# A change to a kernel

A Trainium2 kernel in raw Bass. Each change is traced through the code before it is run; then its result is given, and at the end why.

## The inputs

From the reference program:

~~~python
kernel_name = 'mk_conv_seq_d2_conv_nchw1024_d26d3c'
~~~

The reference program's inputs, by name, type and shape:

~~~text
x: float32 [2, 1024, 64, 64]
L0_conv_w1: float32 [256, 1024, 1, 1]
L0_conv_g1: float32 [256]
L0_conv_b1: float32 [256]
L0_conv_m1: float32 [256]
L0_conv_v1: float32 [256]
L0_conv_w_off: float32 [18, 256, 3, 3]
L0_conv_b_off: float32 [18]
L0_conv_w2: float32 [256, 256, 3, 3]
L0_conv_g2: float32 [256]
L0_conv_b2: float32 [256]
L0_conv_m2: float32 [256]
L0_conv_v2: float32 [256]
L0_conv_w3: float32 [1024, 256, 1, 1]
L0_conv_g3: float32 [1024]
L0_conv_b3: float32 [1024]
L0_conv_m3: float32 [1024]
L0_conv_v3: float32 [1024]
L1_conv_Wt: float32 [512, 1024]
L1_conv_Wp: float32 [512, 1024]
L1_conv_Wg: float32 [512, 1024]
L1_conv_Wz: float32 [1024, 512]
L1_conv_gn_w: float32 [1024]
L1_conv_gn_b: float32 [1024]
~~~

## The kernel

This version passes the check below. Parts that the changes do not touch are left out, as marked.

~~~python
import concourse.bass as bass
from concourse import mybir
import math
fp32 = mybir.dt.float32
f32r = mybir.dt.float32r
i32 = mybir.dt.int32
ALU = mybir.AluOpType
ACT = mybir.ActivationFunctionType
AX = mybir.AxisListType
IMGS, CIN, CMID, SIDE, CP = 2, 1024, 256, 64, 512
PIX = SIDE * SIDE
NPX = 512
CHUNKS = PIX // NPX
ALLC = IMGS * CHUNKS
ROWS = NPX // SIDE
TILES = NPX // 128
KIN, KMID, KCP = CIN // 128, CMID // 128, CP // 128
TAPS = 9
NOFF = 2 * TAPS
# ... lines 20 to 22 left out
VC = TAPS * CMID
VGROUPS = [(j * 512, min(VC, j * 512 + 512)) for j in range(5)]
HALF = PIX // 256
WIDE = (TAPS, 7)
GAMMA = 0.0001
ALPHA2 = [(math.sqrt((2.0 * GAMMA) ** o / math.factorial(o) * math.exp(-2.0 * GAMMA))) ** 2 for o in range(3)]
PAIRS = IMGS * PIX // 256
UNITS = PAIRS * TAPS
PADS = sum((7 if w else 0) + (3 if w < TAPS else 0) for w in WIDE)
GD = 3
GROUPS = 3 * KCP
# ... lines 34 to 37 left out
def tap(u):
    return ORDER[u % TAPS]
def gathers(u):
    return 1 if tap(u) < WIDE[u // TAPS // (PAIRS // IMGS)] else 2
# ... lines 42 to 48 left out
def gather_count(u, i):
    return sum(gathers(v) for v in range(u + 1) if slot_of(v, i) == slot_of(u, i))
ALONE = 4
def shared(p):
    return p >= ALONE
def prod_count(u):
    return u + 1 - ALONE * TAPS
def corner(u, c):
    return 2 + (c if gathers(u) == 1 else (0, 2, 1, 3)[c])
def f_points():
# ... lines 59 to 65 stand in the diff
def p_points(start):
    ends, n = [], start
# ... lines 68 to 74 stand in the diff
P_ENDS = p_points(F_ENDS[-1])
ENDS = F_ENDS + P_ENDS
def sums_due(k):
    return [p for p in range(PAIRS) for e in [next(i for i, n in enumerate(ENDS) if n >= TAPS * p + TAPS)] if e + (2 if e < len(F_ENDS) - 2 else 1) == k]
TAB_OPS = 22
def adds_by(x):
    return max(0, min(64, 3 * (x - 3) // 2, x + 4))
def at_least(eng, sem, value):
    if value > 0:
        eng.wait_ge(sem, value)
def product(nc, out, wh, wl, xh, xl, first, last):
    nc.tensor.matmul(out, wh, xh, start=first, stop=False)
# ... lines 87 to 91 left out
        self.at = 8320
    def put(self, name, shape, dt=fp32, at=None):
        size = 4
        for n in shape[1:]:
            size *= n
        if at is None:
            at = self.at
            self.at += (size + 31) // 32 * 32
        return self.nc.alloc_sbuf_tensor_at(name, shape, dt, offset=at)
    def region(self, size):
        at = self.at
        self.at += size
        return at
def program(nc, d):
    m = Memory(nc)
    KB = 1024
    G_AT = m.region(24 * KB)
    G = [[m.put(f"g{i}_{j}", [128, 4, CMID], at=G_AT + 4 * KB * (2 * j + i)) for j in range(GD)] for i in range(2)]
    A_AT = m.region(8 * KB)
    A = m.put("a", [128, 4, CMID], at=A_AT)
    G[0].append(m.put("g0_3", [128, 4, CMID], at=A_AT + 4 * KB))
    AO_AT = m.region(2 * KB)
    AO = m.put("ao", [128, 2, CMID], at=AO_AT)
    TBL = [m.put(f"tbl{i}", [128, 2, TAPS, 6]) for i in range(3)]
# ... lines 116 to 127 left out
    R1 = m.region(16 * KB)
    W1H, W1L = (m.put(n, [128, KIN * CMID], f32r, at=R1 + i * 8 * KB) for i, n in enumerate(("w1h", "w1l")))
    R2 = m.region(36 * KB)
    XIN = [m.put(f"xin{i}", [128, 2, NPX], at=R2 + 4 * KB * i) for i in range(XR)]
    XH = [m.put(f"xh{i}", [128, 2, NPX], f32r, at=R2 + 4 * KB * (XR + i)) for i in range(XR)]
    XL = [m.put(f"xl{i}", [128, 2, NPX], f32r, at=R2 + 4 * KB * (2 * XR + i)) for i in range(XR)]
    R3 = m.region(54 * KB)
    W2H, W2L = (m.put(n, [128, KMID, VC], f32r, at=R3 + i * 18 * KB) for i, n in enumerate(("w2h", "w2l")))
    VB = [m.put(f"vb{i}", [128, TAPS, CMID], at=R3 + 36 * KB + 9 * KB * i) for i in range(2)]
    R5 = m.region(30 * KB)
    O1H = [m.put(f"o1h{i}", [128, KMID, ROWS + 2, SIDE], f32r, at=R5 + 5 * KB * i) for i in range(3)]
    O1L = [m.put(f"o1l{i}", [128, KMID, ROWS + 2, SIDE], f32r, at=R5 + 5 * KB * (3 + i)) for i in range(3)]
# ... lines 140 to 144 left out
    BASE = m.put("base", [128, 2 * HALF, NOFF])
    BOFF = m.put("boff", [128, HALF, NOFF])
    BASEI = m.put("basei", [128, IMGS, HALF, TAPS])
    OFFS = m.put("offs", [128, HALF, NOFF])
    POS, FLF, GTT = (m.put(n, [128, HALF, NOFF]) for n in ("pos", "flf", "gtt"))
    FLI = m.put("fli", [128, HALF, NOFF], i32)
    TAB = m.put("tab", [128, HALF, TAPS, 6])
    W1R = m.put("w1r", [128, KIN * CMID], at=G_AT)
    W2R = m.put("w2r", [128, KMID, VC], at=G_AT + 8 * KB)
    W3H, W3L = (m.put(n, [128, KMID, CIN], f32r, at=R1 + i * 8 * KB) for i, n in enumerate(("w3h", "w3l")))
    XF = m.put("xf", [128, KIN, NPX], at=R2)
    wl_at = [R2 + 16 * KB, R2 + 24 * KB] + [R3 + 8 * KB * i for i in range(6)] + [R5 + 40 * KB, R5 + 48 * KB, None, R5 + 60 * KB + 128]
    WLH = [m.put(f"wlh{i}", [128, KIN, 128], f32r, at=R2 + 32 * KB if at is None else at) for i, at in enumerate(wl_at)]
    WLL = [m.put(f"wll{i}", [128, KIN, 128], f32r, at=R5 + 56 * KB if at is None else at + 4 * KB) for i, at in enumerate(wl_at)]
    TS = m.put("ts", [128, NPX], at=R3 + 48 * KB)
    GS = m.put("gs", [128, NPX], at=R3 + 50 * KB)
    ACL = m.put("acl", [128, 2, CMID], at=R3 + 52 * KB)
    X1H, X1L = (m.put(n, [128, KIN, NPX], f32r, at=R5 + 16 * KB * i) for i, n in enumerate(("x1h", "x1l")))
    O2H, O2L = (m.put(n, [128, KMID, NPX], f32r, at=R5 + 32 * KB + 4 * KB * i) for i, n in enumerate(("o2h", "o2l")))
    STAGE_AT = [R5 + 68 * KB + 128, R5 + 60 * KB + 128, R5 + 64 * KB + 128]
    STAGE = [m.put(f"stage{i}", [128, 1024], at=at) for i, at in enumerate(STAGE_AT)]
# ... lines 166 to 171 stand in the diff
    YH, YL = (m.put(n, [128, KCP, NPX], f32r, at=R2 + 8 * KB * i) for i, n in enumerate(("yh", "yl")))
    UB = [m.put(f"ub{i}", [128, NPX], at=R5 + 32 * KB + 2 * KB * i) for i in range(2)]
    z_at = [at + 2 * KB * i for g in range(GROUPS) for at in (wl_at[g] or R2 + 32 * KB, wl_at[g] + 4 * KB if wl_at[g] else R5 + 56 * KB) for i in range(2)]
    z_at += [R5 + 2 * KB * i for i in range(16)] + [R5 + 36 * KB, R5 + 38 * KB, R3 + 48 * KB, R3 + 50 * KB, R3 + 52 * KB, AO_AT, STAGE_AT[0]]
    Z = [m.put(f"z{i}", [128, NPX], at=at) for i, at in enumerate(z_at)]
    ZST = m.put("zst", [128, CHUNKS * KIN, 6], at=STAGE_AT[0] + 2 * KB)
    XT = XB + [m.put(f"xt{i}", [128, 2, NPX], at=at + 4 * KB * (i % 4)) for i, at in enumerate([R1] * 4 + [G_AT] * 4 + [R2] * 4)]
    BANK = [nc.alloc_psum_tensor(f"bank{i}", [128, NPX], fp32) for i in range(8)]
    ACC = BANK[0:2]
    RING = [BANK[i] for i in (2, 3, 4, 7)]
# ... lines 182 to 191 left out
    def sem(name):
        used.append(nc.alloc_semaphore(name))
        return used[-1]
    def sems(name, n):
        return [sem(f"{name}{i}") for i in range(n)]
    w1_in, w2_in = sems("w1_in", 4), sems("w2_in", len(VGROUPS))
    wo_in, bn_in, tabc_in, cst_in = (sem(n) for n in ("wo_in", "bn_in", "tabc_in", "cst_in"))
    eps_set, std_done, bn_chain = sem("eps_set"), sem("std_done"), sem("bn_chain")
    bi_step = sem("bi_step")
    pad_set, zero_set, pad_out = sem("pad_set"), sem("zero_set"), sem("pad_out")
    w1h_done, w1l_done, woh_done, wol_done, w2h_done, w2l_done = (sem(n) for n in ("w1h_done", "w1l_done", "woh_done", "wol_done", "w2h_done", "w2l_done"))
    x_in, xh_done, xl_done, x_used = sems("x_in", XR), sem("xh_done"), sem("xl_done"), sem("x_used")
# ... lines 204 to 214 stand in the diff
    gs_done, pg_done, ppg_done, ts_done, t_out = sem("gs_done"), sem("pg_done"), sem("ppg_done"), sem("ts_done"), sem("t_out")
    sums_set, tot_done, totp_done, coef_done = sem("sums_set"), sem("tot_done"), sem("totp_done"), sem("coef_done")
    t_in, u_done, u2_done, yh_done, yl_done = sem("t_in"), sem("u_done"), sem("u2_done"), sem("yh_done"), sem("yl_done")
    z_done, z_ev, y_used, stat_done, ag_done = sem("z_done"), sem("z_ev"), sem("y_used"), sem("stat_done"), sem("ag_done")
    dev_done = sem("dev_done")
    mu_done, var_done, fin_chain, fstd_done, fin_ready = sem("mu_done"), sem("var_done"), sem("fin_chain"), sem("fstd_done"), sem("fin_ready")
    xb_in, sum_done, o_done, out_done = sems("xb_in", len(XT)), sem("sum_done"), sem("o_done"), sems("out_done", 8)
    x_v = d["x"].rearrange("i (k p) n -> i p k n", p=128)
    out_v = d["out"].rearrange("i (k p) n -> i p k n", p=128)
    def stores(img):
        return 2 if WIDE[img] in (0, TAPS) and WIDE[img] else 3 if WIDE[img] else 1
    def vb_count(tiles, b):
        return 16 * sum(stores(i // (CHUNKS * TILES)) for i in range(b, tiles, 2))
# ... lines 228 to 233 left out
    def stage_slot(w):
        return w % 3 if w < 2 + GROUPS - 1 else 0
# ... lines 236 to 243 left out
    def weight_view(w, w3, wl, wz):
        if w < 2:
            return w3[:, w, :]
        if w < 2 + GROUPS:
            return wl[w - 2][:].rearrange("p k c -> p (k c)")
        at = 2 * (w - 2 - GROUPS)
# ... lines 250 to 254 left out
    with nc.Block() as block:
        @block.sync
        def _(sp):
            def load_x(i):
                s, q = divmod(i, 4)
                at_least(sp, xl_done, i - XR + 1)
                sp.dma_start(XIN[i % XR][:], x_v[s // CHUNKS][:, 2 * q:2 * q + 2, s % CHUNKS * NPX:(s % CHUNKS + 1) * NPX]).then_inc(x_in[i % XR], 16)
            def store_v(s, t):
                tile = TILES * s + t
# ... lines 264 to 266 left out
                sp.wait_ge(v_ev, 5 * (tile + 1))
                if w:
                    wide = d["vwide"][img]
                    for dy in range(2):
                        row = HEAD - SIDE * dy
                        dst = wide[row:row + w * PIX].rearrange("(t r) c -> r t c", r=PIX)[px:px + 128, :, CMID * dy:CMID * dy + CMID]
                        sp.dma_start(dst, VB[b][:, 0:w, :]).then_inc(vb_out[b], 16)
                if w < TAPS:
                    dst = d["vone"][img][HEAD:HEAD + (TAPS - w) * PIX].rearrange("(t r) c -> r t c", r=PIX)[px:px + 128]
                    sp.dma_start(dst, VB[b][:, w:TAPS, :]).then_inc(vb_out[b], 16)
            def stage(w):
                if stage_user(w) is not None:
                    sp.wait_ge(wl_done, stage_user(w) + 1)
                src = d["w3"][:, w * CIN:(w + 1) * CIN] if w < 2 else d["wl1"][:, (w - 2) * 1024:(w - 1) * 1024] if w < 2 + GROUPS else \
                    d["wz"][:, (w - 2 - GROUPS) * 1024:(w - 1 - GROUPS) * 1024]
                sp.dma_start(STAGE[stage_slot(w)][:], src).then_inc(st_in[stage_slot(w)], 16)
            for q in range(4):
                cols = slice(512 * q, 512 * q + 512)
                sp.dma_start(W1R[:, cols], d["w1"][:, cols]).then_inc(w1_in[q], 16)
                if q < XR:
                    load_x(q)
            for dst, src in ((BN1, "bn1"), (BN2, "bn2"), (BN3, "bn3")):
                sp.dma_start(dst[:], d[src]).then_inc(bn_in, 16)
            for i in range(XR, 2 * XR):
                load_x(i)
            for j, (lo, hi) in enumerate(VGROUPS):
                if j == 2:
                    load_x(2 * XR)
                sp.dma_start(W2R[:, :, lo:hi], d["w2"][:, :, lo:hi]).then_inc(w2_in[j], 16)
            for dst, src in ((WO, "woff"), (SEL, "sel")):
                sp.dma_start(dst[:], d[src]).then_inc(wo_in, 16)
            for dst, src in ((BASE, "base"), (BOFF, "boff"), (BASEI, "basei")):
                sp.dma_start(dst[:], d[src]).then_inc(tabc_in, 16)
            for dst, src in ((IDENT, "ident"), (ONES, "ones"), (GN, "gn")):
                sp.dma_start(dst[:], d[src]).then_inc(cst_in, 16)
            def table(i):
                img, h = divmod(i, 2)
                sp.wait_ge(tab_done, i + 1)
                sp.dma_start(d["tbl"][img][:, HALF * h:HALF * h + HALF], TAB[:]).then_inc(tab_out, 16)
            def load_xf(n, h):
                if n == 0:
                    sp.wait_ge(x_used, 4 * ALLC)
                else:
                    sp.wait_ge(x1l_done, KIN * (n - 1) + 4 * h + 4)
                    sp.wait_ge(x1_out[h], 16 * n)
                src = x_v[n // CHUNKS][:, 4 * h:4 * h + 4, n % CHUNKS * NPX:(n % CHUNKS + 1) * NPX]
                sp.dma_start(XF[:, 4 * h:4 * h + 4, :], src).then_inc(xf_in[h], 16)
            for s in range(ALLC + 1):
# ... lines 315 to 319 left out
                if s == ALLC - 1:
                    for p in range(2):
                        sp.wait_ge(ao_out, 16 * (p + 1))
                        sp.dma_start(ACL0[:, 2 * p:2 * p + 2, :], d["acc"][p]).then_inc(acl0_in[p], 16)
                    for w in range(2):
                        stage(w)
# ... lines 326 to 328 left out
                if s:
                    for t in range(TILES):
                        store_v(s - 1, t)
                        if t == 0 and 4 * s + 2 * XR + 3 < 4 * ALLC:
                            load_x(4 * s + 2 * XR + 3)
                        if s == ALLC and t == 0:
                            sp.wait_ge(tr_done, TILES)
                            stage(2)
                        if s == ALLC and t:
                            stage(2 + t)
                        if s == ALLC and t == 3:
                            stage(6)
# ... lines 341 to 368 stand in the diff
                at_least(sp, sum_done, 2 * x1_before(j))
                sp.dma_start(XT[slot][:], d["x1"][j // 4][:, 2 * (j % 4):2 * (j % 4) + 2, :]).then_inc(xb_in[slot], 16)
            def store_out(i):
                n, k = i // KIN % CHUNKS, i % KIN
                sp.wait_ge(o_done, i + 1)
                at_least(sp, out_done[i % 8], 16 * (i // 8))
                sp.dma_start(out_v[i // (KIN * CHUNKS)][:, k, n * NPX:(n + 1) * NPX], Z[i % ZRING][:]).then_inc(out_done[i % 8], 16)
            for h in range(2):
                sp.wait_ge(x1_out[h], 16 * ALLC)
            for j in range(len(XB)):
# ... lines 379 to 383 left out
            sp.wait_ge(z_done, IMGS * ZT)
# ... lines 385 to 391 left out
            for b in range(8):
                sp.wait_ge(out_done[b], 16 * IMGS * ZT // 8)
        @block.gpsimd
        def _(pool):
            nc.gpsimd.memset(AO[:], 0.0).then_inc(pad_set, 1)
            def pads():
                pool.wait_ge(pad_set, 1)
                for img in range(IMGS):
                    w = WIDE[img]
                    if w:
                        t, end = d["vwide"][img], w * PIX + HEAD
                        for dst in (t[0:HEAD, 0:CMID], t[0:HEAD - SIDE, CMID:2 * CMID], t[end:end + 96, 0:CMID], t[end + 96:end + FOOT, 0:CMID],
                                    t[end - SIDE:end, CMID:2 * CMID], t[end:end + 96, CMID:2 * CMID], t[end + 96:end + FOOT, CMID:2 * CMID]):
                            pool.dma_start(dst, AO[0:dst.shape[0], 0, :]).then_inc(pad_out, 16)
                    if w < TAPS:
                        t, end = d["vone"][img], (TAPS - w) * PIX + HEAD
                        for dst in (t[0:HEAD], t[end:end + 96], t[end + 96:end + FOOT]):
# ... lines 409 to 415 stand in the diff
            pads()
            for u in range(UNITS):
                p, t = divmod(u, TAPS)
                img = p // (PAIRS // IMGS)
                if u == 0:
                    for b in range(2):
                        pool.wait_ge(vb_out[b], vb_count(TILES * CHUNKS, b))
                    pool.wait_ge(pad_out, 16 * PADS)
                    load_tbl(0)
                    load_tbl(1)
                if p == PAIRS // IMGS and t == 0:
                    for b in range(2):
                        pool.wait_ge(vb_out[b], vb_count(TILES * ALLC, b))
                if t == 0:
                    pool.wait_ge(tbl_in[p % 3], 16 * (p // 3 + 1))
                for i in (1, 0):
                    g, slot = g_in[i][slot_of(u, i)], G[i][slot_of(u, i)]
                    if u == WIDER_FROM + GD:
                        pool.wait_ge(wl_done, 2 + GROUPS)
# ... lines 435 to 447 left out
            pool.wait_ge(g_used[0], UNITS)
# ... lines 449 to 452 left out
        @block.scalar
        def _(act):
            def gather(u):
                p, t = divmod(u, TAPS)
                if t == 0:
                    act.wait_ge(tbl_in[p % 3], 16 * (p // 3 + 1))
                slot = G[1][slot_of(u, 1)]
                act.wait_ge(g_in[1][slot_of(u, 1)], 16 * gather_count(u, 1))
                for c in range(4):
# ... lines 462 to 467 stand in the diff
                    act.dma_start(d["acc"][p], AO[:]).then_inc(ao_out, 16)
            def split_high(w):
                act.wait_ge(st_in[stage_slot(w)], 16 * stage_count(w))
                if w == 0:
                    act.wait_ge(x_used, 4 * ALLC)
                if w == 4:
                    act.wait_ge(v_done, 5 * TILES * ALLC)
                if w == 8:
                    for b in range(2):
# ... lines 477 to 483 stand in the diff
                    act.wait_ge(w3_done, KIN * ALLC)
                nc.scalar.activation(weight_high(w), STAGE[stage_slot(w)][:], ACT.Copy).then_inc(wh_done, 1)
            def x_high(i):
                act.wait_ge(x_in[i % XR], 16 * (i // XR + 1))
                at_least(act, x_used, i - XR + 1)
                nc.scalar.activation(XH[i % XR][:], XIN[i % XR][:], ACT.Copy).then_inc(xh_done, 1)
            def o1(s):
                r, rp = s % 3, (s - 1) % 3
                act.wait_ge(x_used, 4 * s + 4)
# ... lines 493 to 505 left out
            def v_evict(s, t):
                tile = TILES * s + t
# ... lines 508 to 511 left out
            def o2(n):
                if n == 0:
                    act.wait_ge(yp_done, ALLC - 2)
                if n == 1:
                    act.wait_ge(op_done, ALLC)
                act.wait_ge(tr_done, TILES * (n + 1))
# ... lines 518 to 546 left out
            for s in range(ALLC + 2):
                for i in range(4 * s + XR, 4 * s + XR + 3):
                    if i < 4 * ALLC:
                        x_high(i)
                if s == 0:
                    act.wait_ge(bn_chain, 9)
                if s == ALLC:
                    for w in range(2):
                        split_high(w)
                if s < ALLC:
                    o1(s)
                back, tiles = 2 <= s, 1 <= s <= ALLC
                store_sums(7 * s)
                if tiles:
                    v_evict(s - 1, 0)
                if s == ALLC:
                    o2(0)
                if s == 0:
                    w2_high(0)
                    w2_high(1)
                if 4 * s + XR + 3 < 4 * ALLC:
                    x_high(4 * s + XR + 3)
                if s == 0:
                    for j in range(2, len(VGROUPS)):
                        w2_high(j)
                    act.wait_ge(wo_in, 32)
                    act.wait_ge(zero_set, 1)
                    nc.scalar.activation(WOA[:, :, 0:54], WO[:], ACT.Copy)
                    nc.scalar.activation(WOB[:, :, 0:54], WO[:], ACT.Copy).then_inc(woh_done, 1)
                store_sums(7 * s + 1)
                if tiles:
                    v_evict(s - 1, 1)
                store_sums(7 * s + 2)
                if back:
                    act.wait_ge(yp_done, s - 1)
                    at_least(act, op_done, s - 2)
                    nc.scalar.activation(Y[1][:], YP[0:OFFM, :].rearrange("p (r c) -> p r c", c=SIDE), ACT.Copy).then_inc(y_done, 1)
                if s == ALLC + 1:
                    split_high(3)
                store_sums(7 * s + 3)
                store_sums(7 * s + 4)
                if tiles:
                    v_evict(s - 1, 2)
                if s >= ALLC:
                    x1_pair(0, 2 * (s - ALLC))
                store_sums(7 * s + 5)
                if tiles:
                    v_evict(s - 1, 3)
                if s >= ALLC:
# ... lines 596 to 601 stand in the diff
                    act.wait_ge(k_done, (KIN - 1) * (n - 1) + k + 1)
                elif n:
                    act.wait_ge(mm_done, GROUPS * n)
                elif k == 0:
                    act.wait_ge(w3_done, KIN)
                    act.wait_ge(yp_done, ALLC)
                    act.wait_ge(v_done, 5 * TILES * ALLC)
                act.wait_ge(x1_done, KIN * n + k + 1)
                nc.scalar.activation(X1H[:, k, :], XF[:, k, :], ACT.Copy).then_inc(x1h_done, 1)
            def g_evict(j):
                act.wait_ge(mm_done, 3 * j + 1)
                at_least(act, ppg_done, j)
                if j == 0:
                    for b in range(2):
                        act.wait_ge(vb_out[b], vb_count(TILES * ALLC, b))
# ... lines 617 to 625 left out
            def p_gather(c, q, first):
                i = GROUPS * c + q
                at = P_ENDS[i - 1] if i else F_ENDS[-1]
                for u in range(at, min(at + 1, P_ENDS[i])) if first else range(at + 1, P_ENDS[i]):
                    if shared(u // TAPS):
                        gather(u)
# ... lines 632 to 639 left out
                if zc == 0 and k == 0:
                    for h in range(2):
                        act.wait_ge(x1_out[h], 16 * ALLC)
                    act.wait_ge(x1l_done, KIN * ALLC)
                if zc and k < KCP - 1:
                    act.wait_ge(y_used, (KCP - 1) * (zc - 1) + k + 1)
                elif zc:
                    act.wait_ge(z_done, KIN * zc)
                nc.scalar.activation(YH[:, k, :], TB[:, k, :], ACT.Identity, bias=COEF[zc // CHUNKS][:, 0:1]).then_inc(yh_done, 1)
            for k in range(KIN):
# ... lines 650 to 656 stand in the diff
                for q in range(10):
                    if n < ALLC and q == 4:
                        o2(n)
                    p_gather(c, q, True)
                    if q % 3 == 0 and KCP * c + q // 3:
# ... lines 662 to 670 stand in the diff
                    p_gather(c, q, False)
                    if q % 3 == 0 and KCP * c + q // 3:
                        store_t(KCP * c + q // 3 - 1)
                    if n < ALLC and q == 8:
                        store_x1(n, 0)
                    if n == ALLC and q == 4:
                        for k in range(KCP):
                            y_scale(0, k)
                        for k in range(KCP):
                            y_high(0, k)
                    if n == ALLC and q in (3, 5, 6, 7):
                        split_high(2 + GROUPS + (3, 5, 6, 7).index(q))
# ... lines 683 to 686 left out
                for q in (10, 11):
# ... lines 688 to 690 left out
                    store_sums(len(F_ENDS) + GROUPS * c + q)
# ... lines 692 to 724 left out
        def _(v):
            def add_products(u, t, p, h):
                slot = G[1][slot_of(u, 1)][:].rearrange("p a c -> p (a c)")
                acc = A[:, 2:4, :].rearrange("p a c -> p (a c)")
                steps = (TAPS - 1) * (p - ALONE) + t
# ... lines 730 to 733 left out
                if t == 0:
                    at_least(v, fold_done, p)
                    nc.vector.tensor_tensor(acc, slot[:, 0:2 * CMID], slot[:, 2 * CMID:4 * CMID], ALU.add).then_inc(g_used[1], 1)
                elif h == 0:
                    v.wait_ge(g_used[1], u)
                    nc.vector.tensor_tensor(acc, acc, slot[:, 0:2 * CMID], ALU.add).then_inc(half_done, 1)
                else:
                    v.wait_ge(half_done, steps)
                    nc.vector.tensor_tensor(acc, acc, slot[:, 2 * CMID:4 * CMID], ALU.add).then_inc(g_used[1], 1)
            def corner_sum(u, i, c, t, p):
                slot, w = G[i][slot_of(u, i)], corner(u, c)
                acc, scale = A[:, 2 * i + c % 2, :], TBL[p % 3][:, i, tap(u), w:w + 1]
                if c == 0:
                    v.wait_ge(g_in[i][slot_of(u, i)], 16 * gather_count(u, i))
                if t == 0 and c < 2:
                    at_least(v, fold_done, p)
                    nc.vector.tensor_scalar(acc, slot[:, c, :], scale, None, ALU.mult).then_inc(a_done[i], 1)
# ... lines 751 to 755 left out
                ins = nc.vector.scalar_tensor_tensor(out=acc, in0=slot[:, c, :], scalar=scale, in1=acc, op0=ALU.mult, op1=ALU.add)
# ... lines 757 to 760 left out
            def gather(u):
                p, t = divmod(u, TAPS)
                if t == 0:
                    v.wait_ge(tbl_in[p % 3], 16 * (p // 3 + 1))
                if shared(p):
                    for c in range(3):
                        corner_sum(u, 0, c, t, p)
                    add_products(u, t, p, 0)
                    corner_sum(u, 0, 3, t, p)
                    add_products(u, t, p, 1)
                else:
                    for c in range(4):
                        for i in range(2):
                            corner_sum(u, i, c, t, p)
                if t == TAPS - 1:
                    fold(p, u)
            def fold(p, u):
                if p == 0:
                    v.wait_ge(pad_out, 16 * PADS)
                at_least(v, ao_out, 16 * p)
# ... lines 781 to 784 left out
                if not shared(p):
                    v.wait_ge(a_done[1], 3 * u + 3)
                nc.vector.tensor_tensor(AO[:, 1, :], A[:, 2, :], A[:, 3, :], ALU.add).then_inc(fold_done, 1)
            def f_gather(s, point):
                i = 7 * s + point
                for u in range(F_ENDS[i - 1] if i else 0, F_ENDS[i]):
                    gather(u)
            def p_gather(c, q, first):
                i = GROUPS * c + q
                at = P_ENDS[i - 1] if i else F_ENDS[-1]
                for u in range(at, min(at + 1, P_ENDS[i])) if first else range(at + 1, P_ENDS[i]):
                    gather(u)
            def split_low(w):
                v.wait_ge(wh_done, w + 1)
                nc.vector.tensor_tensor(weight_low(w), STAGE[stage_slot(w)][:], weight_high(w).bitcast(fp32), ALU.subtract).then_inc(wl_done, 1)
# ... lines 800 to 819 left out
            def tables(i):
                img, h = divmod(i, 2)
                count = TAB_OPS * i
                def link(ins):
                    nonlocal count
                    count += 1
                    ins.then_inc(tab_chain, 1)
                    v.wait_ge(tab_chain, count)
                if i == 0:
                    v.wait_ge(tabc_in, 48)
                at_least(v, tab_out, 16 * i)
                v.wait_ge(off_done, 4 * i + 4)
                link(nc.vector.tensor_tensor(POS[:], OFFS[:], BOFF[:], ALU.add))
                link(nc.vector.tensor_tensor(POS[:], BASE[:, HALF * h:HALF * h + HALF, :], POS[:], ALU.add))
                link(nc.vector.tensor_scalar(POS[:], POS[:], -1.0, float(SIDE), ALU.max, ALU.min))
                link(nc.vector.tensor_copy(FLI[:], POS[:]))
                link(nc.vector.tensor_copy(FLF[:], FLI[:]))
                link(nc.vector.tensor_tensor(GTT[:], FLF[:], POS[:], ALU.subtract))
                link(nc.vector.tensor_scalar(GTT[:], GTT[:], 0.0, None, ALU.is_gt))
                link(nc.vector.tensor_tensor(FLF[:], FLF[:], GTT[:], ALU.subtract))
                link(nc.vector.tensor_tensor(POS[:], POS[:], FLF[:], ALU.subtract))
                link(nc.vector.tensor_scalar(GTT[:], POS[:], -1.0, 1.0, ALU.mult, ALU.add))
                link(nc.vector.scalar_tensor_tensor(out=GTT[:], in0=FLF[:], scalar=0.0, in1=GTT[:], op0=ALU.is_ge, op1=ALU.mult))
                link(nc.vector.scalar_tensor_tensor(out=GTT[:], in0=FLF[:], scalar=SIDE - 1.0, in1=GTT[:], op0=ALU.is_le, op1=ALU.mult))
                link(nc.vector.scalar_tensor_tensor(out=POS[:], in0=FLF[:], scalar=SIDE - 2.0, in1=POS[:], op0=ALU.is_le, op1=ALU.mult))
                fy, fx = (FLF[:].rearrange("p t (k c) -> p t k c", c=2)[:, :, :, c] for c in range(2))
                hi, lo = (a[:].rearrange("p t (k c) -> p t k c", c=2) for a in (POS, GTT))
                for c, (a, b) in enumerate(((lo, lo), (hi, lo), (lo, hi), (hi, hi))):
                    link(nc.vector.tensor_tensor(TAB[:, :, :, 2 + c], a[:, :, :, 0], b[:, :, :, 1], ALU.mult))
                ix = GTT[:].rearrange("p t o -> p (t o)")[:, 0:HALF * TAPS].rearrange("p (t k) -> p t k", k=TAPS)
                ints = TAB[:].bitcast(i32)
                link(nc.vector.tensor_scalar(ix, fy, float(SIDE), None, ALU.mult))
                link(nc.vector.tensor_tensor(ix, ix, fx, ALU.add))
                link(nc.vector.tensor_tensor(ix, ix, BASEI[:, img], ALU.add))
                link(nc.vector.tensor_copy(ints[:, :, :, 0], ix))
                link(nc.vector.tensor_scalar(ix, ix, float(SIDE), None, ALU.add))
                nc.vector.tensor_copy(ints[:, :, :, 1], ix).then_inc(tab_done, 1)
# ... lines 857 to 895 left out
            for s in range(ALLC + 2):
# ... lines 897 to 899 left out
                if s == ALLC:
                    for w in range(2):
                        split_low(w)
                f_gather(s, 0)
                if s < ALLC:
                    o1_low(s)
                f_gather(s, 1)
# ... lines 907 to 918 left out
                for point in (2, 3):
                    f_gather(s, point)
# ... lines 921 to 924 left out
                if s == ALLC + 1:
                    split_low(3)
                f_gather(s, 4)
                if s >= ALLC:
                    residual_pair(0, 2 * (s - ALLC))
                if s >= 2:
                    at = (s - 2) % 4 * TILES
                    v.wait_ge(op_done, s - 1)
                    nc.vector.tensor_copy(OFFS[:, at:at + TILES, :], OP[:, 0:TILES * NOFF].rearrange("p (t o) -> p t o", o=NOFF)).then_inc(off_done, 1)
                f_gather(s, 5)
                if s % 4 == 1 and 5 <= s < ALLC:
                    tables((s - 5) // 4)
                f_gather(s, 6)
                if s >= ALLC:
                    residual_pair(0, 2 * (s - ALLC) + 1)
                if s == ALLC:
                    split_low(2)
# ... lines 942 to 962 left out
                for i in range(3):
                    ins = nc.vector.tensor_scalar(COEF[img][:, i:i + 1], PT[:, 3 * img + i:3 * img + i + 1], ALPHA2[i], None, ALU.mult)
                ins.then_inc(coef_done, 1)
            def y_square(zc, k):
                v.wait_ge(u_done, KCP * zc + k + 1)
                nc.vector.tensor_tensor(TB[:, k, :], UB[k % 2][:], TB[:, k, :], ALU.mult).then_inc(u2_done, 1)
            def y_low(zc, k):
                v.wait_ge(yh_done, KCP * zc + k + 1)
                nc.vector.scalar_tensor_tensor(out=YL[:, k, :], in0=TB[:, k, :], scalar=COEF[zc // CHUNKS][:, 0:1], in1=YH[:, k, :].bitcast(fp32),
                                               op0=ALU.add, op1=ALU.subtract).then_inc(yl_done, 1)
# ... lines 973 to 980 stand in the diff
                    if n < ALLC and q == 5:
                        o2_low(n)
                    p_gather(c, q, True)
                    if q % 3 == 2:
# ... lines 985 to 995 stand in the diff
                    if n == ALLC and q == 4:
                        for k in range(KCP):
                            y_square(0, k)
                        for k in range(KCP):
                            y_low(0, k)
                    if n == ALLC and q in (3, 5, 6, 7):
                        split_low(2 + GROUPS + (3, 5, 6, 7).index(q))
                for q in (10, 11):
                    if n < ALLC:
# ... lines 1005 to 1065 left out
        def _(pe):
            def conv1(s, q):
# ... lines 1068 to 1073 left out
                for kk in range(2):
                    k = 2 * q + kk
                    for c in range(KMID):
                        at = k * CMID + 128 * c
                        last = product(nc, ACC[c][:], W1H[:, at:at + 128], W1L[:, at:at + 128], XH[i % XR][:, kk, :], XL[i % XR][:, kk, :], k == 0, k == KIN - 1)
                last.then_inc(x_used, 1)
            def taps(s, t):
                tile, r = TILES * s + t, s % 3
# ... lines 1082 to 1109 left out
            def select(s):
                pe.wait_ge(ys_done, s + 1)
                at_least(pe, off_done, s)
                for t in range(TILES):
                    for dx in range(3):
                        last = nc.tensor.matmul(OP[:, t * NOFF:(t + 1) * NOFF], Y[dx][:].rearrange("p r c -> p (r c)")[:, 128 * t:128 * t + 128],
                                                SEL[:, dx, :], start=dx == 0, stop=dx == 2)
                last.then_inc(op_done, 1)
            def transposes(n, i):
                if n == 0 and i == 0:
                    pe.wait_ge(cst_in, 48)
                    pe.wait_ge(o1_done, KMID * ALLC)
                if n == 1 and i == 0:
# ... lines 1123 to 1134 stand in the diff
                high, low = o2_tiles(n)
                if n == 0 and i == 0:
                    pe.wait_ge(wl_done, 2)
                if i == 0:
                    pe.wait_ge(o2l_done, KMID * (n + 1))
                if n == CHUNKS + 1 and i == 0:
                    pe.wait_ge(coef_done, 1)
                for o in (2 * i, 2 * i + 1):
                    at_least(pe, xr_done, KIN * n + o - 3 if n else o - 1)
                    for k in range(KMID):
# ... lines 1145 to 1147 left out
            for s in range(ALLC + 2):
# ... lines 1149 to 1153 left out
                if s == ALLC:
                    for i in range(TILES):
# ... lines 1156 to 1173 left out
            def project(c, q, k):
                wh, wl = WLH[q][:, k, :], WLL[q][:, k, :]
                return product(nc, RING[(GROUPS * c + q) % 4][:], wh, wl, X1H[:, k, :], X1L[:, k, :], k == 0, k == KIN - 1)
# ... lines 1177 to 1179 left out
            for c in range(ALLC):
                n = c + 1
                for q in range(10):
                    ring_free(GROUPS * c + q)
# ... lines 1184 to 1198 left out
                for q in (10, 11):
                    ring_free(GROUPS * c + q)
# ... lines 1201 to 1228 left out
            for zc in range(ALLC):
                if zc == 0:
                    for j in range(GROUPS * ALLC, GROUPS * ALLC + 4):
                        ring_free(j)
                    pe.wait_ge(xr_done, KIN * ALLC)
                for m in range(KIN):
                    i = KIN * zc + m
                    if zc == 0 and m % 2 == 0:
                        pe.wait_ge(wl_done, 2 + GROUPS + m // 2 + 1)
# ... lines 1238 to 1254 left out
def build(nc, d):
    def dram(name, shape):
        return nc.dram_tensor(name, shape, fp32, kind="Internal").ap()
    d["vwide"] = [dram(f"vwide{i}", [HEAD + w * PIX + FOOT, 2 * CMID]) if w else None for i, w in enumerate(WIDE)]
    d["vone"] = [dram(f"vone{i}", [HEAD + (TAPS - w) * PIX + FOOT, CMID]) if w < TAPS else None for i, w in enumerate(WIDE)]
    d["tbl"] = [dram(f"tbl_d{i}", [128, 2 * HALF, TAPS, 6]) for i in range(IMGS)]
    d["acc"] = [dram(f"acc{p}", [128, 2, CMID]) for p in range(PAIRS)]
# ... lines 1262 to 1264 left out
def kernel(**inputs):
# ... lines 1266 to 1275 left out
    w1 = per_part(g["L0_conv_w1"].reshape(CMID, CIN).T).reshape(128, -1)
    wo = g["L0_conv_w_off"].reshape(NOFF, KMID, 128, 3, 3).transpose(2, 1, 3, 4, 0).reshape(128, 6, 54)
    w2 = g["L0_conv_w2"].reshape(CMID, KMID, 128, TAPS).transpose(2, 1, 3, 0).reshape(128, KMID, VC)
    w3 = per_part(g["L0_conv_w3"].reshape(CIN, CMID).T).reshape(128, -1)
# ... lines 1280 to 1287 left out
    tap = np.arange(TAPS)
    base = np.stack([(px // SIDE)[:, :, None] + tap // 3 - 1, (px % SIDE)[:, :, None] + tap % 3 - 1], -1)
    rows = np.stack([HEAD + PIX * np.where(tap < w, tap, tap - w) for w in WIDE])
    arrays = {
        "x": g["x"].reshape(IMGS, CIN, PIX), "w1": w1, "woff": wo, "w2": w2, "w3": w3, "wl1": l1, "wz": wz,
        "ident": np.eye(128, dtype=F), "sel": sel.reshape(OFFM, 3, NOFF), "base": base.reshape(128, -1, NOFF).astype(F),
        "basei": np.broadcast_to(rows[:, None, :], (128, IMGS, HALF, TAPS)).astype(F),
        "boff": np.broadcast_to(g["L0_conv_b_off"], (128, HALF, NOFF)), "ones": np.ones((128, 128), F),
# ... lines 1296 to 1304 left out
~~~

## The check

Each version is built for the chip and then run in the instruction-level simulator with its race detector on. The run must end, and the outputs must be finite and agree with the reference within bounds. A version can fail by a data race, a semaphore race, a deadlock, NaN or inf, wrong values, a read of memory that it has not written, or a refusal by the build. The simulator fills memory that was never written with NaN and refuses most reads of bytes that still belong to an earlier tile.

## Change 1, to the kernel above

~~~diff
--- before.py
+++ after.py
@@ -59,7 +59,7 @@
     ends, n = [], 0
     for s in range(ALLC + 2):
         for point in range(7):
-            if s == 9 and point > 2 or 10 <= s < 15 and point or s == 15 and point in (1, 3):
+            if s == 9 and point > 2 or 10 <= s < 15 and point or s == 15 and point in (1, 3) or s == 17 and point in (1, 3, 5):
                 n += 1
             ends.append(n)
     return ends
@@ -68,7 +68,7 @@
     for c in range(ALLC):
         first = n
         for q in range(GROUPS):
-            n = min(UNITS, first + 2 * TAPS * (q + 1) // GROUPS)
+            n = min(UNITS, first + (2 * TAPS if c else 2 * TAPS - 3) * (q + 1) // GROUPS)
             ends.append(n)
     return ends
 F_ENDS = f_points()
@@ -166,6 +166,7 @@
     ACL0 = m.put("acl0", [128, TILES, CMID], at=STAGE_AT[2])
     O2H0, O2L0 = (m.put(n, [128, KMID, NPX], f32r, at=R5 + at * KB) for n, at in (("o2h0", 5), ("o2l0", 20)))
     G[1].append(m.put("g1_3", [128, 4, CMID], at=STAGE_AT[0]))
+    ACL1 = m.put("acl1", [128, TILES, CMID], at=R5 + 32 * KB)
     WZH, WZL = m.put("wzh", [128, KIN, KCP, 128], f32r, at=R1), m.put("wzl", [128, KIN, KCP, 128], f32r, at=G_AT)
     XB = [m.put(f"xb{i}", [128, 2, NPX], at=G_AT + 16 * KB + 4 * KB * i) for i in range(2)]
     TB = m.put("tb", [128, KCP, NPX], at=A_AT)
@@ -204,11 +205,11 @@
     o1_done, o1h_done, o1l_done, halo_h, halo_l = (sem(n) for n in ("o1_done", "o1h_done", "o1l_done", "halo_h", "halo_l"))
     v_done, v_ev, vb_out = sem("v_done"), sem("v_ev"), sems("vb_out", 2)
     yp_done, y_done, ys_done, op_done, off_done = (sem(n) for n in ("yp_done", "y_done", "ys_done", "op_done", "off_done"))
-    tab_chain, tab_done, tab_out = sem("tab_chain"), sem("tab_done"), sem("tab_out")
+    tab_chain, tab_done, tab_out, tab_last = sem("tab_chain"), sem("tab_done"), sem("tab_out"), sem("tab_last")
     tbl_in, g_in, g_used = sems("tbl_in", 3), [sems(f"g{i}_in", GD + 1) for i in range(2)], sems("g_used", 2)
     prod_done, a_done, half_done, fold_done, ao_out = sem("prod_done"), sems("a_done", 2), sem("half_done"), sem("fold_done"), sem("ao_out")
     st_in, wh_done, wl_done = sems("st_in", 3), sem("wh_done"), sem("wl_done")
-    acl0_in = sems("acl0_in", 2)
+    acl0_in, acl1_in = sems("acl0_in", 2), sems("acl1_in", 2)
     acl_in, tr_done, o2_done, o2h_done, o2l_done = sem("acl_in"), sem("tr_done"), sem("o2_done"), sem("o2h_done"), sem("o2l_done")
     xf_in, w3_done, xr_done, x1_done, x1_out = sems("xf_in", 2), sem("w3_done"), sem("xr_done"), sem("x1_done"), sems("x1_out", 2)
     x1h_done, x1l_done, k_done, mm_done = sem("x1h_done"), sem("x1l_done"), sem("k_done"), sem("mm_done")
@@ -341,28 +342,32 @@
                 if s > 4 and s % 4 == 2:
                     table((s - 6) // 4)
             def load_acl(p):
-                if p == 2:
+                if p == 4:
                     for b in range(2):
                         sp.wait_ge(vb_out[b], vb_count(TILES * ALLC, b))
                 sp.wait_ge(ao_out, 16 * (p + 1))
                 sp.wait_ge(tr_done, 2 * p)
                 sp.dma_start(ACL[:], d["acc"][p]).then_inc(acl_in, 16)
-            for w in range(7, 12):
+            for p in (2, 3):
+                if p == 2:
+                    sp.wait_ge(op_done, ALLC)
+                sp.wait_ge(ao_out, 16 * (p + 1))
+                sp.dma_start(ACL1[:, 2 * p - 4:2 * p - 2, :], d["acc"][p]).then_inc(acl1_in[p - 2], 16)
+            for w in range(7, 13):
                 stage(w)
             for c in range(ALLC):
                 n = c + 1
-                if c == 0:
-                    stage(12)
                 if n < ALLC:
-                    load_acl(2 * n)
+                    if n > 1:
+                        load_acl(2 * n)
                     for h in range(2):
                         load_xf(n, h)
-                    load_acl(2 * n + 1)
+                    if n > 1:
+                        load_acl(2 * n + 1)
                 else:
                     for w in range(2 + GROUPS, 6 + GROUPS):
                         stage(w)
                 if c == 0:
-                    table(3)
                     stage(13)
             def load_x1(j):
                 slot = x1_slot(j)
@@ -409,7 +414,10 @@
                             pool.dma_start(dst, AO[0:dst.shape[0], 0, :]).then_inc(pad_out, 16)
             def load_tbl(p):
                 img, k = divmod(p, PAIRS // IMGS)
-                pool.wait_ge(tab_out, 16 * (2 * img + k // (HALF // 2) + 1))
+                if 2 * img + k // (HALF // 2) < 3:
+                    pool.wait_ge(tab_out, 16 * (2 * img + k // (HALF // 2) + 1))
+                else:
+                    pool.wait_ge(tab_last, 16)
                 at_least(pool, fold_done, p - 2)
                 pool.dma_start(TBL[p % 3][:], d["tbl"][img][:, 2 * k:2 * k + 2]).then_inc(tbl_in[p % 3], 16)
             pool.wait_ge(o1_done, KMID * 3)
@@ -462,6 +470,14 @@
                     w = corner(u, c)
                     ins = nc.scalar.activation(slot[:, c, :], slot[:, c, :], ACT.Copy, scale=TBL[p % 3][:, 1, tap(u), w:w + 1])
                 ins.then_inc(prod_done, 1)
+            def f_gather(s, point):
+                i = 7 * s + point
+                for u in range(F_ENDS[i - 1] if i else 0, F_ENDS[i]):
+                    if shared(u // TAPS):
+                        gather(u)
+            def table():
+                act.wait_ge(tab_done, 4)
+                act.dma_start(d["tbl"][1][:, HALF:2 * HALF], TAB[:]).then_inc(tab_last, 16)
             def store_sums(k):
                 for p in sums_due(k):
                     act.wait_ge(fold_done, p + 1)
@@ -477,7 +493,7 @@
                         act.wait_ge(vb_out[b], vb_count(TILES * ALLC, b))
                 if w == 10:
                     act.wait_ge(op_done, ALLC)
-                    act.wait_ge(tab_out, 16 * 4)
+                    act.wait_ge(tab_last, 16)
                 if w == 1 + GROUPS:
                     act.wait_ge(wl_done, GROUPS)
                 if w == 2 + GROUPS:
@@ -596,6 +612,9 @@
                     x1_pair(0, 2 * (s - ALLC) + 1)
                 if s == ALLC:
                     split_high(2)
+                if s > ALLC:
+                    for point in range(6):
+                        f_gather(s, point)
                 store_sums(7 * s + 6)
             def x1_high(n, k):
                 if n and k < KIN - 1:
@@ -650,7 +669,7 @@
                 x1_high(0, k)
             for h in range(2):
                 store_x1(0, h)
-            for w in range(4, 10):
+            for w in range(4, 8):
                 split_high(w)
             for c in range(ALLC):
                 n = c + 1
@@ -662,9 +681,15 @@
                         t_evict(KCP * c + q // 3 - 1)
                     if q % 3 == 1:
                         g_evict(KCP * c + q // 3)
-                    if c == 0 and q == 3:
-                        for w in range(10, 2 + GROUPS):
+                    if c == 0 and q in (1, 2):
+                        split_high(7 + q)
+                    if c == 0 and q == 2:
+                        table()
+                    if c == 0 and q == 4:
+                        for w in range(10, 1 + GROUPS):
                             split_high(w)
+                    if c == 0 and q == 6:
+                        split_high(1 + GROUPS)
                     if n < ALLC and q >= 7:
                         x1_pair(n, q - 7)
                     store_sums(len(F_ENDS) + GROUPS * c + q)
@@ -973,8 +998,9 @@
             v.wait_ge(sums_set, IMGS)
             for k in range(KIN):
                 x1_low(0, k)
-            for w in range(4, 10):
+            for w in range(4, 8):
                 split_low(w)
+            tables(3)
             for c in range(ALLC):
                 n = c + 1
                 for q in range(10):
@@ -985,11 +1011,13 @@
                         taylor(KCP * c + q // 3)
                     if c == CHUNKS and q == 3:
                         coefficients(0)
-                    if c == 0 and q == 2:
-                        tables(3)
-                    if c == 0 and q == 3:
-                        for w in range(10, 2 + GROUPS):
+                    if c == 0 and q in (1, 2):
+                        split_low(7 + q)
+                    if c == 0 and q == 4:
+                        for w in range(10, 1 + GROUPS):
                             split_low(w)
+                    if c == 0 and q == 6:
+                        split_low(1 + GROUPS)
                     if n < ALLC and 6 <= q <= 9:
                         residual_pair(n, q - 6)
                     p_gather(c, q, False)
@@ -1123,12 +1151,12 @@
                     pe.wait_ge(off_done, ALLC)
                 if i == 0:
                     at_least(pe, xr_done, KIN * n)
-                if i % 2 == 0 and n:
-                    pe.wait_ge(acl_in, 16 * (2 * n + i // 2 - 1))
+                if i % 2 == 0 and n > 1:
+                    pe.wait_ge(acl_in, 16 * (2 * n + i // 2 - 3))
                 elif i % 2 == 0:
-                    pe.wait_ge(acl0_in[i // 2], 16)
+                    pe.wait_ge((acl0_in, acl1_in)[n][i // 2], 16)
                 for k in range(KMID):
-                    tile = ACL[:, i % 2, 128 * k:128 * k + 128] if n else ACL0[:, i, 128 * k:128 * k + 128]
+                    tile = ACL[:, i % 2, 128 * k:128 * k + 128] if n > 1 else (ACL0, ACL1)[n][:, i, 128 * k:128 * k + 128]
                     last = nc.tensor.transpose(transpose_bank(n, k)[:, 128 * i:128 * i + 128], tile, IDENT[:])
                 last.then_inc(tr_done, 1)
             def expand_pair(n, i):
~~~

### Trace

1. Hunks in order.
- f_points adds units at s=17, points 1, 3 and 5. p_points gives c=0 15 units instead of 18.
- ACL1, [128,4,256] fp32, 4 KiB, is placed at R5+32KB. New semaphores are tab_last and acl1_in[2].
- SP: acc[2] and acc[3] go to ACL1 before stages 7..12. load_acl now starts at p=4. table(3) leaves SP.
- Pool: load_tbl uses tab_last for table 3.
- ACT: new f_gather and table(). split_high(10) waits tab_last. f_gather runs for s > ALLC near the end of the s body. Weights 8..13 move to q=1, 2, 4 and 6.
- DVE: tables(3) moves before the c loop, and the splits move to match.
- PE: transposes(1, i) read ACL1, and the acl_in count shifts by two.

2. Unit counts. ALLC=16, PAIRS=32, UNITS=288. The old F list gives 4 (s=9) + 30 (s=10..14) + 2 (s=15) = 36. Three more give 39. P for c=0 is 39 + 15(q+1)//12 = 40, 41, 42, 44, 45, 46, 47, 49, 50, 51, 52, 54. At c=1 the start is 54, as before, so the later ends are unchanged. Units 36, 37 and 38 have p=4, and `shared(p)` is p >= 4, so each needs ACT products.

3. sums_due. Pairs 0..3 still end at indices 75, 86, 96 and 108. Pair 4 reaches 45 at F length 126 + 4 = 130 and is due at 131, which is c=0 q=5. `store_sums` is called there, so no pair is skipped.

4. ACL1 bytes. It covers R5+32..36KB, exactly O2H. Could O2H for n=1 overwrite it before it is read? `act.wait_ge(tr_done, TILES * (n + 1))` demands 8, so all of chunk 1's transposes are complete. The earlier user of those bytes was guarded for o2(1) by op_done 16, and SP takes the same wait before the load. The declarations at lines 140 to 144 are left out. Slices are 2p-4 = 0:2 and 2:4, matching acc[p]'s [128,2,256].

5. acl counts. n=2, i=0 waits 16*(4+0-3)=16, which load_acl(4) supplies; i=2 waits 32, from load_acl(5). load_acl(4) waits tr_done 8, and the vb_out waits moved with the first use of ACL. Each acl1_in receives a single DMA of 16. The counts agree.

6. Table 3. tables(3) waits tab_out 48, from SP's table(0..2) at s=6, 10 and 14, and off_done 16. ACT's `act.wait_ge(tab_done, 4)` precedes the DMA, and split_high(10), which writes R5+40KB, waits tab_last 16. Pool reads table 3 only from pair 24 on, behind tab_last. These orders hold.

7. Stages. stage(11) needs wl_done 9, given at DVE q=1. stage(12) needs 10, given at q=2. stage(13) needs 13, given at q=4, and split 13 is at q=6. split_high(13)'s wait for wl_done 12 covers STAGE 1 and 2. ACT and DVE place the splits at equal q, so this part advances. WIDER_FROM is left out, so whether Pool's `wl_done, 2 + GROUPS` wait comes too early cannot be settled.

8. The three new units: do ACT and DVE meet in compatible order at s=17? DVE runs `f_gather(s, 0)` with nothing in it, then `f_gather(s, 1)` with gather(36). That unit is p=4, t=0: corners 0..2 for i=0, then `add_products(u, t, p, 0)`, which adds the slot ACT scales in place. prod_count(36) = 36+1-36 = 1, so the helper's purpose is a wait for prod_done 1 (lines 730 to 733 are left out). Without such a wait the read would race with ACT's in-place scaling.

9. ACT's side at s=17. Its order is Y[1], split_high(3), x1_pair(0, 2), x1_pair(0, 3), and only then `if s > ALLC: for point in range(6): f_gather(s, point)`. The first prod_done increment therefore comes after both x1_pair calls.

10. What do x1_pair(0, 2) and (0, 3) need? Their bodies are left out, but the printed structure constrains them. DVE's residual_pair is called at q=6..9 and x1_pair one step later at q>=7; x1_high then waits x1_done. So x1_pair appears to finish what residual_pair produced, signalled by xr_done. DVE calls residual_pair(0, 2) after `f_gather(s, 4)` and residual_pair(0, 3) after `f_gather(s, 6)`, both behind gather(36).

11. Could x1_pair need only PE output instead? PE's expand prints `at_least(pe, xr_done, KIN * n + o - 3 if n else o - 1)`. For n=0, pair 3, o=6, that is xr_done 5. The residual pairs 0 and 1 at s=16 give 4. The fifth comes from residual_pair(0, 2), again behind gather(36). So x1_pair(0, 3) depends on DVE progress by this route also.

12. The cycle: DVE at gather(36) waits for prod_done 1 from ACT; ACT waits in x1_pair(0, 2), or at the latest (0, 3), for the residual or expand results; those wait for residual_pair(0, 2), queued on DVE behind gather(36). The Trainium skill states that ACT and DVE queues are strict FIFO, so neither can skip ahead. Pool's gathers for unit 36 cannot break the cycle.

13. Does the passing version contain the same shape? There the F list held only units 0..35, none shared, so DVE never needed ACT products inside the s loop. In the c loop both engines call p_gather at matching q, with ACT's x1_pair trailing DVE's residual_pair, so that order does not invert. The inversion is new.

14. Weighing. Buffer and count changes close on printed lines. The inversion at s=17 is independent of timing and precedes the whole c loop. The uncertainty is the hidden body of x1_pair, though both plausible readings lead back to DVE. The forecast is a deadlock at s=17.

Verdict before the run: it deadlocks (chance of passing: 7 in 100).

### Result

The version deadlocked.

~~~text
DeadlockException: Deadlock detected!
simulate(): machine quiescent with 9 timeline(s) still parked — deadlock:
  Core 0: DVE waits for ACT, ACT waits for DVE.
  Core 0: DVE is stuck at I-10191 (EventSemaphore, just before kernel.py:761): prod_done (Sem163) is 0 and must be >= 1. ACT I-5267 (Activation, kernel.py:471) would add 1, but comes 8 instructions after I-5255, where ACT is stuck; 251 more instructions would add to it.
  Core 0: ACT is stuck at I-5255 (Activation, kernel.py:544): xr_done (Sem186) is 4 and must be >= 5. DVE I-10216 (TensorScalarPtr, kernel.py:891) would add 1, but comes 15 instructions after I-10191, where DVE is stuck; 123 more instructions would add to it.
  Core 0: SP is stuck at I-660 (DMACopy, kernel.py:283): wl_done (Sem173) is 3 and must be >= 4. DVE I-10213 (TensorTensor, kernel.py:824) would add 1, but comes 13 instructions after I-10191, where DVE is stuck; 14 more instructions would add to it.
  Core 0: PE is stuck at I-19441 (EventSemaphore, just before kernel.py:1143): ys_done (Sem143) is 15 and must be >= 16. DVE I-10211 (TensorCopy, kernel.py:949) would add 1, but comes 12 instructions after I-10191, where DVE is stuck.
  Core 0: PL is stuck at I-1717 (RegisterMove, just before kernel.py:447): g_used1 (Sem162) is 36 and must be >= 37. DVE I-10192 (TensorTensor, kernel.py:761) would 
~~~

## Why change 1 failed

Another version passed the same check. Against the failing version:

~~~diff
--- before.py
+++ after.py
@@ -573,6 +573,7 @@
                     o1(s)
                 back, tiles = 2 <= s, 1 <= s <= ALLC
                 store_sums(7 * s)
+                f_gather(s, 0)
                 if tiles:
                     v_evict(s - 1, 0)
                 if s == ALLC:
@@ -590,9 +591,11 @@
                     nc.scalar.activation(WOA[:, :, 0:54], WO[:], ACT.Copy)
                     nc.scalar.activation(WOB[:, :, 0:54], WO[:], ACT.Copy).then_inc(woh_done, 1)
                 store_sums(7 * s + 1)
+                f_gather(s, 1)
                 if tiles:
                     v_evict(s - 1, 1)
                 store_sums(7 * s + 2)
+                f_gather(s, 2)
                 if back:
                     act.wait_ge(yp_done, s - 1)
                     at_least(act, op_done, s - 2)
@@ -600,22 +603,23 @@
                 if s == ALLC + 1:
                     split_high(3)
                 store_sums(7 * s + 3)
+                f_gather(s, 3)
                 store_sums(7 * s + 4)
+                f_gather(s, 4)
                 if tiles:
                     v_evict(s - 1, 2)
                 if s >= ALLC:
                     x1_pair(0, 2 * (s - ALLC))
                 store_sums(7 * s + 5)
+                f_gather(s, 5)
                 if tiles:
                     v_evict(s - 1, 3)
                 if s >= ALLC:
                     x1_pair(0, 2 * (s - ALLC) + 1)
                 if s == ALLC:
                     split_high(2)
-                if s > ALLC:
-                    for point in range(6):
-                        f_gather(s, point)
                 store_sums(7 * s + 6)
+                f_gather(s, 6)
             def x1_high(n, k):
                 if n and k < KIN - 1:
                     act.wait_ge(k_done, (KIN - 1) * (n - 1) + k + 1)
~~~

The message shows ACT and DVE each waiting on work queued behind the other's stall. The new term `s == 17 and point in (1, 3, 5)` adds units 36, 37 and 38. All belong to pair 4, so `shared(p)` holds and DVE needs ACT's in-place products.

At s=17 DVE reaches unit 36 in `f_gather(s, 1)` and waits for prod_done 1 (36 + 1 - 36). ACT runs its gathers only under `if s > ALLC:`, after both `x1_pair` calls. ACT is stuck at I-5255 on xr_done, 4 against 5, likely in `x1_pair(0, 2)`, and the prod_done increment comes 8 instructions later. The fifth xr_done comes from DVE's I-10216, 15 instructions behind its stall, since `residual_pair(0, 2)` follows `f_gather(s, 4)`. SP, PE and Pool wait on DVE.

The repair deletes the late block. It calls `f_gather(s, 1)` after `store_sums(7 * s + 1)`, and points 3 and 5 at their own places. Units 36 and 37 now precede `x1_pair(0, 2)`, and unit 38 precedes `x1_pair(0, 3)`, matching DVE's order. This cures the cycle.

The deciding rule is in-order issue: the Trainium skill's PSUM page calls the ScalarE and VectorE queues strict FIFO. With waits that never fill, a chip would hang too (not run).

The trace in hindsight. The forecast was right. Steps 8 to 12 decided it: DVE waits for prod_done at unit 36, while ACT's products stand behind `x1_pair`. Steps 8 and 10 to 12 rested on left-out bodies: the prod_done wait in `add_products`, and those of `x1_pair` and `residual_pair`. The message settles them, with prod_done 0 against 1 and xr_done 4 against 5, and DVE I-10216 as the missing increment. The PE route of step 11 is not the reported one, as PE stands at ys_done 15 against 16. Step 7's doubt about Pool's `wl_done, 2 + GROUPS` wait is not reached in this run; the other version keeps that line and passed.

To carry over. When work that needs two in-order engines is moved earlier on one, place the partner's half at the same point on the other. Then check that no wait standing before it on the partner depends on an increment queued behind the first engine's new wait.
